# A change to a kernel

A Trainium2 kernel in raw Bass. Each change is traced through the code before it is run; then its result is given, and at the end why.

## The inputs

From the reference program:

~~~python
kernel_name = 'mk_perceiver_d1_seqx_r4_2d76fa'
~~~

The reference program's inputs, by name, type and shape:

~~~text
x: float32 [64, 32, 256]
ctx_1024: float32 [64, 257, 256]
L0_xattn_w_q: float32 [256, 1024]
L0_xattn_w_k: float32 [256, 1024]
L0_xattn_w_v: float32 [256, 1024]
L0_xattn_w_o: float32 [1024, 256]
L0_attn_Wq: float32 [256, 256]
L0_attn_Wk: float32 [256, 256]
L0_attn_Wv: float32 [256, 256]
L0_attn_Wo: float32 [256, 256]
L0_attn_bo: float32 [256]
L0_ffn_w_gate: float32 [704, 256]
L0_ffn_w_up: float32 [704, 256]
L0_ffn_w_down: float32 [256, 704]
~~~

## The kernel

This version passes the check below. Parts that the changes do not touch are left out, as marked.

~~~python
from contextlib import ExitStack
import concourse.bass as bass
from concourse import mybir
P = 128
ALU = mybir.AluOpType
ACT = mybir.ActivationFunctionType
F32 = mybir.dt.float32
U32 = mybir.dt.uint32
AX_X = mybir.AxisListType.X
LN_EPS = 1e-5
MASK_ADD = -10000.0
NEG_HUGE = -3.0e38
# ... lines 13 to 19 left out
class Chain:
    def __init__(self, eng, sem, per_tile):
        self.eng, self.sem, self.per_tile = eng, sem, per_tile
    def begin(self, tile):
        self.base, self.n = tile * self.per_tile, 0
    def __call__(self, ins):
        self.n += 1
        assert self.n <= self.per_tile
        ins.then_inc(self.sem, 1)
        self.eng.wait_ge(self.sem, self.base + self.n)
    def later(self, ins):
        self.n += 1
        ins.then_inc(self.sem, 1)
    def sync(self):
        self.eng.wait_ge(self.sem, self.base + self.n)
    def end(self):
        assert self.n == self.per_tile, (self.n, self.per_tile)
def perceiver_layer(nc, x, ctx_1024, xw_q, xw_k, xw_v, xw_o, sw_q, sw_k, sw_v, sw_o, sb_o,
                    w_gate, w_up, w_down, out):
    B, SQ, D = x.shape
    SK = ctx_1024.shape[1]
    XI = xw_q.shape[1]
    F = w_gate.shape[0]
    H = 16
    XD, SD = XI // H, D // H
    N = B * SQ
    T = N // P
    BT = P // SQ
    KD = D // P
    XP = XI // P
    FC = -(-F // P)
    FR = F - (FC - 1) * P
    NB, FB = D // QBLK, F // QBLK
    HG = P // SQ
    KC = -(-SK // P)
    KR = SK - (KC - 1) * P
    HT = P // SD
    with ExitStack() as ctx:
        def sb(name, shape, dt=F32):
# ... lines 59 to 66 stand in the diff
        y_scratch = nc.dram_tensor("y_scratch", (N, D), F32, kind="Internal").ap()
        ident = sb("ident", [P, P])
        xwq = sb("xwq", [P, KD, XI])
        xwk = sb("xwk", [P, KD, XI])
        xwv = sb("xwv", [P, KD, XI])
        xwo = sb("xwo", [P, XP, D])
# ... lines 73 to 76 left out
        wdT = sb("wdT", [P, FC, D])
# ... lines 78 to 82 left out
        NBLK = 2 * FC * NB + KD * FB
# ... lines 84 to 91 left out
        w_gate_at, w_up_at, w_down_at = 0, FC * D, 2 * FC * D
        SLAB = BT * SK * D // P
# ... lines 94 to 103 left out
        with ExitStack() as st1:
            def psb(name, shape, dt=F32):
                return st1.enter_context(nc.sbuf_tensor("x_" + name, shape, dt))
# ... lines 107 to 110 left out
            xcT = psb("xcT", [P, 2 * KD, P])
            qT = psb("qT", [P, XP, P])
            kb = psb("k_blocks", [P, XP, BT, 2, SQ])
# ... lines 114 to 121 stand in the diff
            pair_rows = psb("pair_rows", [P, 2])
            q_red, q_top = psb("q_red", [P, XP]), psb("q_top", [P, XP])
            c_red = psb("c_red", [P, 1])
            tops = psb("tops", [P, 2])
            tops_all = psb("tops_all", [P, 2])
            reach = psb("reach", [P, XP])
# ... lines 128 to 141 left out
            s_k, s_kc, s_kca = sem("k_projected"), sem("k_blocks_dve_ready"), sem("k_blocks_act_ready")
            s_v, s_vc = sem("v_projected"), sem("v_ready")
            s_s, s_sh, s_e, s_p = sem("scores"), sem("shifted"), sem("exp_ready"), sem("probsT_ready")
            s_o, s_oc = sem("out_ready"), sem("oT_ready")
            s_y, s_x1 = sem("y_projected"), sem("x1_ready")
            s_sl, s_slu, s_qu = sem("slab_loaded"), sem("slab_watched"), sem("queries_watched")
            s_d, s_dc = sem("softmax_steps"), sem("slab_steps")
# ... lines 149 to 153 left out
            ctx_heads = ctx_1024.rearrange("(t f) s d -> f s t d", f=BT)
            ctx_slabs = ctx_1024.rearrange("b s d -> (b s d)").rearrange("(t p n) -> p t n", t=T, p=P)
            with nc.Block() as block:
                @block.sync
                def _(sp):
                    def load_rows(part):
                        t0, t1 = PARTS[part]
                        sp.dma_start(xall[:, t0:t1, :], x_dram[:, t0:t1, :]).then_inc(s_x[part], 16)
                        for f in range(BT):
# ... lines 163 to 174 left out
                    load_weight(xwo, xw_o, s_ow)
# ... lines 176 to 178 left out
                    for at, w in ((w_gate_at, w_gate), (w_up_at, w_up)):
                        dst = w_raw[:, at:at + FC * D].rearrange("p (c d) -> p c d", c=FC)
                        sp.dma_start(dst[:, 0:FC - 1, :],
                                     w[0:(FC - 1) * P, :].rearrange("(c p) d -> p c d", p=P)).then_inc(s_w, 16)
                        sp.dma_start(dst[0:FR, FC - 1, :], w[(FC - 1) * P:F, :]).then_inc(s_w, 16)
# ... lines 184 to 193 left out
                def _(pool):
                    def masks():
# ... lines 196 to 198 left out
                        for g in range(HG):
                            rows = slice(g * SQ, (g + 1) * SQ)
# ... lines 201 to 205 left out
                        pool.sem_inc(s_const_ready, 1)
                    def blanks():
# ... lines 208 to 211 left out
                        nc.gpsimd.memset(w_raw[FR:P, w_up_at + (FC - 1) * D:w_up_at + FC * D], 0.0)\
# ... lines 213 to 215 left out
                        nc.gpsimd.memset(wdT[:, FC - 1, :], 0.0)
                        step(nc.gpsimd.memset(causal[:], 0.0))
                        for g in range(HG):
                            rows = slice(g * SQ, (g + 1) * SQ)
                            step(nc.gpsimd.affine_select(out=causal[rows, :], in_=causal[rows, :],
# ... lines 221 to 226 left out
                    step = Chain(pool, s_const, 8 + 2 * HG + 2)
# ... lines 228 to 242 left out
                    pool.sem_inc(s_topsall, 1)
                @block.tensor
                def _(pe):
                    def turn(t):
                        pe.wait_ge(s_xn, t + 1)
                        pe.wait_ge(s_cn, t + 1)
                        for k in range(KD):
                            nc.tensor.transpose(bank[1][:, k * P:(k + 1) * P], xn[:, k * P:(k + 1) * P], ident[:])
                        for k in range(KD):
                            last = nc.tensor.transpose(bank[1][:, (KD + k) * P:(KD + k + 1) * P],
                                                       c_now[:, k * P:(k + 1) * P], ident[:])
                        last.then_inc(s_t, 1)
                    def project_q(t):
                        if not (isinstance(t, int) and t == 0):
                            pe.wait_ge(s_x1, t)
                        for j in range(XP):
                            for k in range(KD):
                                last = nc.tensor.matmul(bank67[:, j // 4, (j % 4) * P:(j % 4 + 1) * P],
# ... lines 261 to 263 left out
                    def project_k(t):
                        pe.wait_ge(s_tc, t + 1)
                        for j in range(XP):
                            for k in range(KD):
                                last = nc.tensor.matmul(bank[2 + j // 4][:, (j % 4) * P:(j % 4 + 1) * P],
# ... lines 269 to 271 left out
                    def scores(t):
                        pe.wait_ge(s_qc, t + 1)
                        pe.wait_ge(s_kc, t + 1)
                        pe.wait_ge(s_kca, t + 1)
                        for j in range(XP):
                            for b in range(BT):
                                last = nc.tensor.matmul(bank[0][b * SQ:(b + 1) * SQ, j * 2 * SQ:(j + 1) * 2 * SQ],
                                                        qT[:, j, b * SQ:(b + 1) * SQ],
                                                        kb[:, j, b].rearrange("p h k -> p (h k)"),
                                                        start=True, stop=True, tile_position=(0, b * SQ))
                        last.then_inc(s_s, 1)
                    def project_v(t, last_o):
                        if last_o is not None:
                            pe.wait_ge(s_oc, last_o)
                        for half in range(2):
                            for k in range(KD):
                                last = nc.tensor.matmul(bank45[:, half, :], xcT[:, KD + k, :],
# ... lines 289 to 308 stand in the diff
                    pe.wait_ge(s_kw, 16)
                    project_k(0)
                    pe.wait_ge(s_qw, 16)
                    project_q(0)
                    pe.wait_ge(s_wabs, 2)
                    for j in range(XP):
                        last = nc.tensor.matmul(bank[1][:, j:j + 1], wk_abs[:, 0, j * P:(j + 1) * P], ones[:, 0:1],
                                                start=True, stop=True)
                    last.then_inc(s_col, 1)
                    scores(0)
                    pe.wait_ge(s_vw, 16)
                    project_v(0, None)
                    pe.wait_ge(s_colc, 1)
                    turn(1)
                    pe.wait_ge(s_ow, 16)
# ... lines 324 to 341 stand in the diff
                    pe.wait_ge(s_x1, T)
                    output(T - 1)
                @block.scalar
                def _(act):
                    def turned(src):
                        return src.rearrange("p (k n) -> p k n", n=P)
                    def copy_xc(t):
                        act.wait_ge(s_t, t + 1)
                        nc.scalar.copy(xcT[:], turned(bank[1][:])).then_inc(s_tc, 1)
                    def copy_q(t):
                        act.wait_ge(s_q, t + 1)
                        act.wait_ge(s_qu, t + 1)
                        nc.scalar.copy(qT[:].rearrange("p (a j) n -> p a (j n)", a=2), bank67[:]).then_inc(s_qc, 1)
                    def exp(t):
                        act.wait_ge(s_sh, t + 1)
                        nc.scalar.activation(pr[:], pr[:], ACT.Exp).then_inc(s_e, 1)
                    def copy_v(t):
                        act.wait_ge(s_v, t + 1)
# ... lines 360 to 366 stand in the diff
                    def spread_k(t):
                        act.wait_ge(s_k, t + 1)
                        for i in range(2):
                            rows = slice(i * XD, (i + 1) * XD)
                            last = nc.scalar.copy(kb[rows, 4:8, :, i, :].rearrange("p j b k -> p (j b) k"),
                                                  bank[3][rows, :].rearrange("p (n k) -> p n k", k=SQ))
                        last.then_inc(s_kca, 1)
                    act.wait_ge(s_c[0], 16 * BT)
# ... lines 375 to 379 left out
                    act.wait_ge(s_c[1], 16 * BT)
# ... lines 381 to 392 left out
                    act.wait_ge(s_c[2], 16 * BT)
# ... lines 394 to 408 left out
                def _(dve):
                    def tile_of(buf, t):
                        return buf[:, bass.ds(t, 1), :].rearrange("p o d -> p (o d)")
                    def normalise(t):
                        nc.vector.tensor_scalar(xn[:], tile_of(xall, t), mv[:, bass.ds(t, 1), 0:1].rearrange(
                            "p o e -> p (o e)"), rstd[:, bass.ds(t, 1)], ALU.subtract, ALU.mult).then_inc(s_xn, 1)
                    def spread_k(t):
                        dve.wait_ge(s_k, t + 1)
                        for i in range(2):
                            rows = slice(i * XD, (i + 1) * XD)
                            last = nc.vector.tensor_copy(kb[rows, 0:4, :, i, :].rearrange("p j b k -> p (j b) k"),
                                                         bank[2][rows, :].rearrange("p (n k) -> p n k", k=SQ))
                        last.then_inc(s_kc, 1)
                    def softmax_shift(t):
                        dve.wait_ge(s_s, t + 1)
                        step(nc.vector.scalar_tensor_tensor(
                            out=pr[:], in0=bank[0][:].rearrange("p (h k) -> p h k", h=H), scalar=XD ** -0.5,
                            in1=key_mask[:, 0:SQ].unsqueeze(1).to_broadcast([P, H, SQ]),
                            op0=ALU.mult, op1=ALU.add))
                        step(nc.vector.tensor_reduce(pm[:], pr[:], AX_X, ALU.max))
                        nc.vector.tensor_tensor(pr[:], pr[:], pm[:].unsqueeze(2).to_broadcast([P, H, SQ]),
# ... lines 430 to 444 left out
                    def softmax_divide(t):
                        dve.wait_ge(s_e, t + 1)
                        step(nc.vector.tensor_reduce(psum_[:], pr[:], AX_X, ALU.add))
                        step(nc.vector.reciprocal(pinv[:], psum_[:]))
# ... lines 449 to 458 stand in the diff
                                                ALU.add).then_inc(s_x1, 1)
                    def row_statistics(part):
                        t0, t1 = PARTS[part]
# ... lines 462 to 468 left out
                        start(nc.vector.tensor_scalar(ve[:, t0:t1], mv[:, t0:t1, 1], LN_EPS, None, ALU.add))
                        dve.sem_inc(s_ve, 1)
                    def tile_step(t, residual, context, rows, spread, slice_):
# ... lines 472 to 480 left out
                        if rows:
                            dve.wait_ge(s_t, t + 2)
                            normalise(t + 2)
                        if spread:
                            spread_k(t + 1)
                        if slice_:
# ... lines 487 to 493 stand in the diff
                    dve.sem_inc(s_qu, 1)
                    nc.vector.memset(kb[:], 0.0).then_inc(s_blank, 1)
                    nc.vector.memset(q_top[:], 0.0)
                    start.begin(0)
# ... lines 498 to 504 stand in the diff
                    dve.wait_ge(s_wabs, 1)
                    nc.vector.tensor_tensor(wk_abs[:, 0, :], wk_abs[:, 0, :], wk_abs[:, 1, :], ALU.add)\
                        .then_inc(s_wabs, 1)
# ... lines 508 to 510 left out
                    nc.vector.tensor_copy(reach[:], bank[1][:, 0:XP]).then_inc(s_colc, 1)
# ... lines 512 to 532 left out
                    fin = Chain(dve, s_fin, 4)
                    fin.begin(0)
                    fin(nc.vector.tensor_tensor(reach[:], reach[:], q_top[:], ALU.mult))
                    dve.sem_inc(s_reach, 1)
# ... lines 537 to 539 left out
                    fin(nc.vector.tensor_reduce(tops[0:XP, 1:2], bank[0][0:XP, 0:2], AX_X, ALU.max))
                    dve.sem_inc(s_tops, 1)
                    dve.wait_ge(s_topsall, 1)
                    fin(nc.vector.tensor_scalar(twice[:], tops_all[:, 0:1], tops_all[:, 1:2], 2.0 * XD ** -0.5,
# ... lines 544 to 547 left out
        with ExitStack() as st1:
            def psb(name, shape, dt=F32):
                return st1.enter_context(nc.sbuf_tensor("g_" + name, shape, dt))
# ... lines 551 to 567 left out
            qz = psb("q_padded", [P, H, SQ])
            kT = psb("kT", [P, XP, SK])
            v = psb("v", [P, KC, XI])
            sc = psb("scores", [P, 2, SK])
            neg_max = psb("neg_max", [P, H // HG])
            esum = psb("exp_sum", [P, H // HG])
            einv = psb("exp_inv", [P, H // HG])
            pT = psb("probsT", [P, 2, KC, P])
            oT = psb("oT", [P, XP, SQ])
# ... lines 577 to 587 left out
            s_p = sem("g_probs_ready")
# ... lines 589 to 591 left out
            s_oc = sem("g_oT_ready")
# ... lines 593 to 604 left out
            with nc.Block() as block:
                @block.sync
                def _(sp):
                    with failed(sp):
                        sp.dma_start(xall[:], x_dram).then_inc(s_xl, 16)
                        sp.sem_inc(s_yd, 16)
# ... lines 611 to 629 left out
                def _(pe):
                    with failed(pe):
# ... lines 632 to 640 left out
                        pe.sem_inc(s_ct, 1)
                        with pe.Fori(0, B) as b:
# ... lines 643 to 658 left out
                            for n in range(NKV):
                                if n >= 2:
                                    pe.wait_ge(s_kvc, b * NKV + n)
                                for k in range(KD):
# ... lines 663 to 665 left out
                                    else:
                                        c, half = divmod(n - XP, 2)
# ... lines 668 to 675 left out
                            def scores(g):
                                for r in range(HG):
                                    h = g * HG + r
                                    last = nc.tensor.matmul(bank[1 + g % 2][r * SQ:(r + 1) * SQ, 0:SK], qz[:, h, :],
                                                            kT[:, h // 2, :], start=True, stop=True,
                                                            tile_position=(0, r * SQ))
                                last.then_inc(s_s, 1)
                            scores(0)
                            for g in range(G):
                                if g + 1 < G:
                                    scores(g + 1)
                                pe.wait_ge(s_p, b * G + g + 1)
# ... lines 688 to 693 left out
                                for r in range(HG):
                                    h = g * HG + r
                                    half = (h % 2) * XD
# ... lines 697 to 703 left out
                            pe.wait_ge(s_oc, b + 1)
# ... lines 705 to 710 left out
                def _(act):
                    with failed(act):
# ... lines 713 to 717 left out
                        act.sem_inc(s_kvc, 1)
                        act.sem_inc(s_yc, 1)
                        with act.Fori(0, B) as b:
                            act.wait_ge(s_ct, b + 2)
                            nc.scalar.copy(ctxT[:], keys[:, :, 0:SK]).then_inc(s_cc, 1)
                            for n in range(NKV):
                                act.wait_ge(s_kv, b * NKV + n + 1)
                                if n < XP:
                                    nc.scalar.copy(kT[:, n, :], bank45[:, n % 2, 0:SK]).then_inc(s_kvc, 1)
                                else:
                                    c, half = divmod(n - XP, 2)
                                    m = crows(c)
                                    nc.scalar.copy(v[0:m, c, half * VH:(half + 1) * VH],
                                                   bank45[0:m, n % 2, 0:VH]).then_inc(s_kvc, 1)
# ... lines 732 to 742 left out
                            nc.scalar.copy(oT[:], bank67[:, 0, 0:XP * SQ].rearrange("p (j q) -> p j q", j=XP))\
                                .then_inc(s_oc, 1)
                            act.wait_ge(s_y, b + 1)
                            act.wait_ge(s_yd, 16 * b + 16)
                            nc.scalar.copy(y[:], bank67[0:SQ, 1, 0:D]).then_inc(s_yc, 1)
                @block.vector
                def _(dve):
                    with failed(dve):
# ... lines 751 to 759 left out
                        nc.vector.tensor_scalar(ve[:], mv[:, :, 1], LN_EPS, None, ALU.add).then_inc(s_ve, 1)
# ... lines 761 to 770 left out
                        with dve.Fori(0, B) as b:
                            step.begin(b)
                            dve.wait_ge(s_q, b + 1)
                            for half in range(2):
                                rows = slice(half * XD, (half + 1) * XD)
                                nc.vector.tensor_copy(
                                    qz[rows, :, :].rearrange("p (j o) q -> p o j q", o=2)[:, half],
                                    bank[0][rows, 0:XP * SQ].rearrange("p (j q) -> p j q", j=XP)).then_inc(s_qc, 1)
                            for g in range(G):
# ... lines 780 to 789 left out
                                dve.sem_inc(s_p, 1)
                            step.end()
                        dve.wait_ge(s_yl, 16)
                        nc.vector.tensor_tensor(xall[:].rearrange("p t d -> p (t d)"),
                                                xall[:].rearrange("p t d -> p (t d)"),
                                                xnT[:].rearrange("p k n -> p (k n)"), ALU.add).then_inc(s_x1, 1)
                        dve.wait_ge(s_x1, 1)
        with ExitStack() as st2:
            def psb(name, shape, dt=F32):
                return st2.enter_context(nc.sbuf_tensor(name, shape, dt))
# ... lines 800 to 804 left out
            a_kb = psb("a_kblocks", [P, KD, BT, HT, SQ])
            a_v = psb("a_v", [P, H, SD + 1])
            a_s = psb("a_s", [P, H, SQ])
            a_sT = psb("a_sT", [P, H, SQ])
            a_m = psb("a_m", [P, H])
            a_inv = psb("a_inv", [P, H])
# ... lines 811 to 826 left out
            f_hqT = psb("f_hqT", [P, FC, P])
            f_out = psb("f_out", [P, D])
# ... lines 829 to 832 left out
            s_n_xt, s_n_xc = sem("n_xn_turned"), sem("n_xnT_ready")
            s_a_qk, s_a_qc, s_a_kb = sem("a_qk_projected"), sem("a_qT_ready"), sem("a_kblocks_ready")
            s_a_v, s_a_vc = sem("a_v_projected"), sem("a_v_ready")
            s_a_s, s_a_sh, s_a_e = sem("a_scores"), sem("a_shifted"), sem("a_exp_ready")
# ... lines 837 to 846 left out
            s_f_g, s_f_u, s_f_th, s_f_h = sem("f_gate"), sem("f_up"), sem("f_tanh_ready"), sem("f_hidden_ready")
            s_f_hq, s_f_ht, s_f_hc = sem("f_hq_ready"), sem("f_hq_turned"), sem("f_hqT_ready")
            s_f_d, s_f_out, s_stored = sem("f_down"), sem("f_out_ready"), sem("out_stored")
# ... lines 850 to 859 left out
            wt_bank = (bank45[:, 0, :], bank45[:, 1, :], bank67[:, 0, :])
            groups = []
            for at, dst in ((w_gate_at, wgT), (w_up_at, wuT)):
                for k in range(KD):
                    for c0, c1 in ((0, 4), (4, FC)):
# ... lines 865 to 867 left out
            for c0 in range(0, FC, 2):
                for rows, cs in ((P, [c for c in (c0, c0 + 1) if F - c * P >= P]),
                                 (FR, [c for c in (c0, c0 + 1) if F - c * P < P])):
                    if cs:
                        groups.append(([(w_down_at + k * F + c * P, rows, P, (i * KD + k) * P)
                                        for i, c in enumerate(cs) for k in range(KD)], rows, len(cs) * D,
# ... lines 874 to 885 stand in the diff
                    sp.sem_inc(s_stored, 16)
                    with sp.Fori(0, T) as t:
                        sp.wait_ge(s_f_out, t + 2)
                        sp.dma_start(out_dram[:, bass.ds(t, 1), :].rearrange("p o d -> p (o d)"),
                                     f_out[:]).then_inc(s_stored, 16)
                    sp.wait_ge(s_stored, 16 * T + 16)
                @block.gpsimd
                def _(pool):
# ... lines 894 to 896 left out
                    def rescale_x(t):
                        pool.wait_ge(s_f_xr, t + 1)
                        if not (isinstance(t, int) and t == 0):
# ... lines 900 to 909 left out
                    def residual(t):
                        pool.wait_ge(s_x2, t + 1)
                        nc.gpsimd.tensor_tensor(a_res[:], xall[:, bass.ds(t, 1), :].rearrange("p o d -> p (o d)"),
                                                bo_rows[:], ALU.add).then_inc(s_a_res, 1)
                    def step(t, project, attend, norm, gate, down):
                        if norm:
                            root(f_ve, f_rstd, s_f_ve, s_f_rstd, t - 1)
                        if attend:
                            pool.wait_ge(s_clear, 2)
                            residual(t)
                        if norm:
                            rescale_x(t - 1)
                    roots(0)
                    nc.gpsimd.memset(a_v[:], 1.0).then_inc(s_clear, 1)
                    nc.gpsimd.memset(f_hqT[:], 0.0).then_inc(s_clear, 1)
# ... lines 925 to 927 left out
                def _(pe):
                    def turn_weights(first):
                        if first + per_step >= len(groups):
                            pe.wait_ge(s_wq, T - W0)
                        for n, (parts, rows, width, dst) in list(enumerate(groups))[first:first + per_step]:
                            if n >= len(wt_bank):
                                pe.wait_ge(s_wtc, n + 1 - len(wt_bank))
                            for src, m, r, col in parts:
# ... lines 936 to 944 stand in the diff
                            for b in range(BT):
                                last = nc.tensor.matmul(bank[2][b * SQ:(b + 1) * SQ, j * HT * SQ:(j + 1) * HT * SQ],
                                                        a_qT[:, j, b * SQ:(b + 1) * SQ],
# ... lines 948 to 960 stand in the diff
                        pe.wait_ge(s_n_xn, t + 1)
                        for k in range(KD):
# ... lines 963 to 976 stand in the diff
                        if projected:
                            pe.wait_ge(s_a_vc, t + 3)
                        else:
                            pe.wait_ge(s_f_h, t)
                        pe.wait_ge(s_f_xq, t + 1)
                        for k in range(KD):
# ... lines 983 to 992 stand in the diff
                                    last = nc.tensor.matmul(dst[:, c0 // 512, 0:c1 - c0], f_xqT[:, k, :],
                                                            w[:, k, c0:c1], start=(k == 0), stop=(k == KD - 1))
                            last.then_inc(done, 1)
                    def values(t):
# ... lines 997 to 999 left out
                        pe.sem_inc(s_a_begun, 1)
                        for h in range(H):
                            for b in range(BT):
                                rows = slice(b * SQ, (b + 1) * SQ)
                                last = nc.tensor.matmul(bank[1][rows, h * (SD + 1):(h + 1) * (SD + 1)],
                                                        a_sT[rows, h, :], a_v[rows, h, :], start=True, stop=True,
                                                        tile_position=(b * SQ, b * SQ))
                        last.then_inc(s_a_o, 1)
                    def project_qk(t):
                        pe.wait_ge(s_n_xc, t + 1)
                        for c, (w, j) in enumerate(((swq, 0), (swq, 1), (swk, 0), (swk, 1))):
                            for k in range(KD):
                                last = nc.tensor.matmul(bank[3][:, c * P:(c + 1) * P], w[:, k, j * P:(j + 1) * P],
                                                        n_xnT[:, k, :], start=(k == 0), stop=(k == KD - 1))
                        last.then_inc(s_a_qk, 1)
                    def project_v(t, hidden):
                        if hidden is not None:
                            pe.wait_ge(s_f_h, hidden)
                        for k in range(KD):
                            last = nc.tensor.matmul(bank67[:, 1, D:2 * D], n_xnT[:, k, :], swv[:, k, :],
                                                    start=(k == 0), stop=(k == KD - 1))
                        last.then_inc(s_a_v, 1)
                    def turn_o(t):
                        pe.wait_ge(s_a_oc, t + 1)
                        for k in range(KD):
                            last = nc.tensor.transpose(bank[0][:, k * P:(k + 1) * P], a_o[:, k * P:(k + 1) * P],
                                                       ident[:])
                        last.then_inc(s_a_ot, 1)
                    def output(t):
                        pe.wait_ge(s_a_otc, t + 1)
                        for k in range(KD):
                            last = nc.tensor.matmul(bank[1][:, 0:D], a_oT[:, k, :], swo[:, k, :],
                                                    start=(k == 0), stop=(k == KD - 1))
# ... lines 1033 to 1062 stand in the diff
                            turn_o(t)
                    steps(pe, step)
                @block.scalar
                def _(act):
                    def copy_weights(first):
                        for n, (parts, rows, width, dst) in list(enumerate(groups))[first:first + per_step]:
                            act.wait_ge(s_wt, n + 1)
                            nc.scalar.copy(dst, wt_bank[n % len(wt_bank)][0:rows, 0:width]).then_inc(s_wtc, 1)
                    def turned(src, n):
# ... lines 1072 to 1081 stand in the diff
                    def exp(t):
                        act.wait_ge(s_a_sh, t + 1)
                        nc.scalar.activation(a_s[:], a_s[:], ACT.Exp).then_inc(s_a_e, 1)
                    def copy_xq(t):
                        act.wait_ge(s_f_xt, t + 1)
                        nc.scalar.copy(f_xqT[:], turned(bank67[:, 1, :], KD)).then_inc(s_f_xc, 1)
                    def tanh(t):
                        act.wait_ge(s_f_g, t + 1)
                        nc.scalar.activation(f_th[:], bank45[:].rearrange("p a n -> p (a n)")[:, 0:F], ACT.Tanh,
# ... lines 1091 to 1094 left out
                    def copy_qk(t):
                        act.wait_ge(s_a_qk, t + 1)
                        nc.scalar.copy(a_qT[:], turned(bank[3][:, :], KD)).then_inc(s_a_qc, 1)
                        for h in range(HT):
                            last = nc.scalar.activation(
                                a_kb[:, :, :, h, :], bank[3][:, KD * P:].rearrange("p (j b k) -> p j b k", j=KD, b=BT),
                                ACT.Copy, scale=head_rows[:, h:h + 1])
                        last.then_inc(s_a_kb, 1)
                    def copy_v(t):
                        act.wait_ge(s_a_v, t + 1)
                        nc.scalar.copy(a_v[:, :, 0:SD], bank67[:, 1, D:2 * D].rearrange("p (h d) -> p h d", h=H))\
                            .then_inc(s_a_vc, 1)
                    def copy_oT(t):
                        act.wait_ge(s_a_ot, t + 1)
                        nc.scalar.copy(a_oT[:], turned(bank[0][:, :], KD)).then_inc(s_a_otc, 1)
                    def step(t, project, attend, norm, gate, down):
                        if gate:
# ... lines 1112 to 1119 stand in the diff
                            copy_xn(t + 1)
                        if attend:
                            exp(t)
                        if gate and attend:
# ... lines 1124 to 1129 stand in the diff
                            grid(f_hn[:], f_grid[:], s_f_hs, s_f_hg, t - 2)
                        if project and not attend:
                            act.wait_ge(s_clear, 2)
                        if project:
                            copy_v(t + 1)
                        if attend:
                            copy_oT(t)
                    steps(act, step)
                @block.vector
                def _(dve):
                    dve.sem_inc(s_x2, 1)
                    dve.sem_inc(s_f_out, 1)
                    a_step = Chain(dve, s_a, A_STEPS)
                    x_step = Chain(dve, s_fx, X_STEPS)
                    f_step = Chain(dve, s_f, F_STEPS)
                    def tile_of(t):
                        return xall[:, bass.ds(t, 1), :].rearrange("p o d -> p (o d)")
                    def blocks(a):
                        return a.rearrange("p (n e) -> p n e", e=QBLK)
                    def normalise_n(t):
                        nc.vector.tensor_scalar(n_xn[:], tile_of(t),
                                                n_mv[:, bass.ds(t, 1), 0:1].rearrange("p o e -> p (o e)"),
                                                n_rstd[:, bass.ds(t, 1)], ALU.subtract, ALU.mult).then_inc(s_n_xn, 1)
# ... lines 1153 to 1159 stand in the diff
                            dve.wait_ge(s_a_s, t + 1)
                            a_step.later(nc.vector.scalar_tensor_tensor(
                                out=a_s[:], in0=bank[2][:].rearrange("p (h k) -> p h k", h=H), scalar=D ** -0.5,
                                in1=causal[:].unsqueeze(1).to_broadcast([P, H, SQ]), op0=ALU.mult, op1=ALU.add))
                        if project and attend:
                            dve.wait_ge(s_n_xt, t + 1)
                            normalise_n(t + 1)
                        if attend:
                            a_step.sync()
                            a_step.later(nc.vector.tensor_reduce(a_m[:], a_s[:], AX_X, ALU.max))
                        if norm:
# ... lines 1171 to 1173 left out
                            x_step.later(nc.vector.tensor_tensor(tile_of(t - 1), bank[1][:, 0:D], a_res[:], ALU.add))
                        if attend:
                            a_step.sync()
                            nc.vector.tensor_tensor(a_s[:], a_s[:], a_m[:].unsqueeze(2).to_broadcast([P, H, SQ]),
                                                    ALU.subtract).then_inc(s_a_sh, 1)
                        if norm:
                            x_step.sync()
                            dve.sem_inc(s_x2, 1)
                            x_step(nc.vector.bn_stats(f_stats[:], tile_of(t - 1)))
                            dve.sem_inc(s_f_st, 1)
                            x_step(nc.vector.bn_aggr(f_mv[:], f_stats[:]))
                            nc.vector.tensor_scalar(f_ve[:], f_mv[:, 1:2], LN_EPS, None, ALU.add).then_inc(s_f_ve, 1)
                        if attend:
                            dve.wait_ge(s_a_e, t + 1)
                            nc.vector.transpose(a_sT[:], a_s[:]).then_inc(s_a_st, 1)
                        if norm:
                            if gate:
                                dve.wait_ge(s_f_xq, t - 1)
                            dve.wait_ge(s_f_rstd, t)
                            x_step(nc.vector.tensor_scalar(f_xn[:], tile_of(t - 1), f_mv[:, 0:1], f_rstd[:],
# ... lines 1194 to 1197 left out
                        if gate:
                            f_step.begin(t - 2)
                            dve.wait_ge(s_f_th, t - 1)
                            f_step.later(nc.vector.scalar_tensor_tensor(
                                out=f_h[:], in0=f_th[:], scalar=1.0,
                                in1=bank45[:].rearrange("p a n -> p (a n)")[:, 0:F], op0=ALU.add, op1=ALU.mult))
                        if norm:
                            dve.wait_ge(s_f_xg, t)
                            to_grid(nc, x_step, f_xn[:], f_grid_x[:])
                        if gate:
                            f_step.sync()
                            dve.wait_ge(s_f_u, t - 1)
                            f_step.later(nc.vector.scalar_tensor_tensor(
                                out=f_h[:], in0=f_h[:], scalar=0.5,
                                in1=bank67[:].rearrange("p a n -> p (a n)")[:, 0:F], op0=ALU.mult, op1=ALU.mult))
                        if norm:
                            from_grid(nc, x_step, f_xn[:], f_grid_x[:])
                        if gate:
                            f_step.sync()
                            dve.sem_inc(s_f_h, 1)
                            f_step.later(nc.vector.tensor_reduce(f_amax[:], blocks(f_h[:]), AX_X, ALU.max,
                                                                 apply_absolute_value=True))
                        if norm:
                            x_step.sync()
                            dve.sem_inc(s_f_xr, 1)
                            x_step.end()
                        if gate:
# ... lines 1225 to 1228 left out
                        if attend:
                            dve.wait_ge(s_a_o, t + 1)
                            heads = bank[1][:, 0:H * (SD + 1)].rearrange("p (h d) -> p h d", h=H)
                            a_step(nc.vector.reciprocal(a_inv[:].unsqueeze(2), heads[:, :, SD:SD + 1]))
                            nc.vector.tensor_tensor(a_o[:].rearrange("p (h d) -> p h d", h=H), heads[:, :, 0:SD],
                                                    a_inv[:].unsqueeze(2).to_broadcast([P, H, SD]),
# ... lines 1235 to 1250 left out
                    for t0, t1 in N_PARTS:
# ... lines 1252 to 1258 left out
                        dve.sem_inc(s_n_ve, 1)
# ... lines 1260 to 1267 left out
    step(nc.vector.tensor_reduce(amax, w, AX_X, ALU.max, apply_absolute_value=True))
# ... lines 1269 to 1281 left out
    step.later(nc.vector.scalar_tensor_tensor(out=xn, in0=xn, scalar=BELOW_ONE, in1=p2, op0=ALU.mult, op1=ALU.add))
# ... lines 1283 to 1290 left out
    step.later(nc.vector.scalar_tensor_tensor(out=xn, in0=square, scalar=GRID_BASE, in1=xn,
                                              op0=ALU.add, op1=ALU.subtract))
def from_grid(nc, step, xn, square):
    step.sync()
    step.later(nc.vector.scalar_tensor_tensor(out=xn, in0=square, scalar=GRID_BASE, in1=xn,
                                              op0=ALU.add, op1=ALU.subtract))
# ... lines 1297 to 1326 left out
~~~

## The check

Each version is built for the chip and then run in the instruction-level simulator with its race detector on. The run must end, and the outputs must be finite and agree with the reference within bounds. A version can fail by a data race, a semaphore race, a deadlock, NaN or inf, wrong values, a read of memory that it has not written, or a refusal by the build. The simulator fills memory that was never written with NaN and refuses most reads of bytes that still belong to an earlier tile.

## Change 1, to the kernel above

~~~diff
--- before.py
+++ after.py
@@ -59,8 +59,10 @@
             return ctx.enter_context(nc.sbuf_tensor(name, shape, dt))
         def sem(name):
             return ctx.enter_context(nc.semaphore(name))
-        bank = [ctx.enter_context(nc.psum_tensor(f"bank{i}", [P, 512], F32)) for i in range(4)]
-        bank45 = ctx.enter_context(nc.psum_tensor("bank45", [P, 2, 512], F32))
+        bank = [ctx.enter_context(nc.psum_tensor(f"bank{i}", [P, 512], F32)) for i in range(2)]
+        bank2345 = ctx.enter_context(nc.psum_tensor("bank2345", [P, 4, 512], F32))
+        bank += [bank2345[:, 0, :], bank2345[:, 1, :]]
+        bank45 = bank2345[:, 2:4, :]
         bank67 = ctx.enter_context(nc.psum_tensor("bank67", [P, 2, 512], F32))
         x_dram = x.rearrange("b s d -> (b s) d").rearrange("(t p) d -> p t d", p=P)
         out_dram = out.rearrange("b s d -> (b s) d").rearrange("(t p) d -> p t d", p=P)
@@ -114,8 +116,8 @@
             v = psb("v", [P, XI])
             pr = psb("probs", [P, H, SQ])
             pm, psum_, pinv = psb("pmax", [P, H]), psb("psum", [P, H]), psb("pinv", [P, H])
-            pT = psb("probsT", [P, H, P])
-            oT = psb("oT", [P, XP, P])
+            pT = psb("probsT", [P, H, SQ])
+            oT = psb("oT", [P, XP, BT, SQ])
             slab = psb("ctx_slab", [P, SLAB])
             wk_abs = psb("wk_abs", [P, KD, XI])
             ones = psb("ones", [P, 2])
@@ -289,20 +291,25 @@
                                                         xwv[:, k, half * 512:(half + 1) * 512],
                                                         start=(k == 0), stop=(k == KD - 1))
                         last.then_inc(s_v, 1)
-                    def weigh(t):
+                    def weigh(t, spread):
                         pe.wait_ge(s_p, t + 1)
                         pe.wait_ge(s_vc, t + 1)
+                        if spread is not None:
+                            pe.wait_ge(s_kc, spread + 1)
+                            pe.wait_ge(s_kca, spread + 1)
                         for h in range(H):
                             j, half = h // 2, (h % 2) * XD
-                            last = nc.tensor.matmul(bank45[half:half + XD, j // 4, (j % 4) * P:(j % 4 + 1) * P],
-                                                    v[:, h * XD:(h + 1) * XD], pT[:, h, :],
-                                                    start=True, stop=True, tile_position=(0, half))
+                            for b in range(BT):
+                                rows = slice(b * SQ, (b + 1) * SQ)
+                                last = nc.tensor.matmul(bank2345[half:half + XD, b, j * SQ:(j + 1) * SQ],
+                                                        v[rows, h * XD:(h + 1) * XD], pT[rows, h, :],
+                                                        start=True, stop=True, tile_position=(b * SQ, half))
                         last.then_inc(s_o, 1)
                     def output(t):
                         pe.wait_ge(s_oc, t + 1)
                         for j in range(XP):
-                            last = nc.tensor.matmul(bank67[:, 0, 0:D], oT[:, j, :], xwo[:, j, :],
-                                                    start=(j == 0), stop=(j == XP - 1))
+                            last = nc.tensor.matmul(bank67[:, 0, 0:D], oT[:, j].rearrange("p b q -> p (b q)"),
+                                                    xwo[:, j, :], start=(j == 0), stop=(j == XP - 1))
                         last.then_inc(s_y, 1)
                     pe.wait_ge(s_const_ready, 1)
                     turn(0)
@@ -324,18 +331,18 @@
                     with pe.Fori(0, T - 2) as t:
                         project_k(t + 1)
                         project_q(t + 1)
-                        weigh(t)
+                        weigh(t, t + 1)
                         scores(t + 1)
                         project_v(t + 1, t + 1)
                         turn(t + 2)
                         output(t)
                     project_k(T - 1)
                     project_q(T - 1)
-                    weigh(T - 2)
+                    weigh(T - 2, T - 1)
                     scores(T - 1)
                     project_v(T - 1, T - 1)
                     output(T - 2)
-                    weigh(T - 1)
+                    weigh(T - 1, None)
                     pe.wait_ge(s_reach, 1)
                     nc.tensor.matmul(bank[0][0:XP, 0:2], reach[:], pair_rows[:], start=True, stop=True)\
                         .then_inc(s_hb, 1)
@@ -360,7 +367,9 @@
                         nc.scalar.copy(v[:].rearrange("p (a n) -> p a n", a=2), bank45[:]).then_inc(s_vc, 1)
                     def copy_o(t):
                         act.wait_ge(s_o, t + 1)
-                        nc.scalar.copy(oT[:].rearrange("p (a j) n -> p a (j n)", a=2), bank45[:]).then_inc(s_oc, 1)
+                        nc.scalar.copy(oT[:].rearrange("p j b q -> p b j q"),
+                                       bank2345[:, :, 0:XP * SQ].rearrange("p b (j q) -> p b j q", q=SQ))\
+                            .then_inc(s_oc, 1)
                     def copy_keys(t):
                         nc.scalar.copy(c_now[:], crows[:, bass.ds(t, 1), :].rearrange("p o d -> p (o d)"))\
                             .then_inc(s_cn, 1)
@@ -449,10 +458,7 @@
                         step(nc.vector.tensor_tensor(pr[:], pr[:], pinv[:].unsqueeze(2).to_broadcast([P, H, SQ]),
                                                      ALU.mult))
                     def turn_probs():
-                        for b in range(BT):
-                            rows = slice(b * SQ, (b + 1) * SQ)
-                            step(nc.vector.transpose(pT[rows, :, rows], pr[rows, :, :]))
-                        dve.sem_inc(s_p, 1)
+                        nc.vector.transpose(pT[:], pr[:]).then_inc(s_p, 1)
                     def add_residual(t):
                         dve.wait_ge(s_y, t + 1)
                         nc.vector.tensor_tensor(tile_of(xall, t), bank67[:, 0, 0:D], tile_of(xall, t),
@@ -487,7 +493,7 @@
                             weight_slice(w_step, t - W0)
                         step.end()
                     start = Chain(dve, s_ln, 3 * len(PARTS))
-                    step = Chain(dve, s_d, 2 + 1 + 3 + BT)
+                    step = Chain(dve, s_d, 2 + 1 + 3)
                     slab_step = Chain(dve, s_dc, 1)
                     w_step = Chain(dve, s_dw, 9)
                     dve.sem_inc(s_x1, 1)
@@ -498,7 +504,6 @@
                     row_statistics(0)
                     dve.wait_ge(s_rstd, 1)
                     normalise(0)
-                    nc.vector.memset(pT[:], 0.0)
                     dve.wait_ge(s_kw, 16)
                     nc.vector.tensor_scalar(wk_abs[:].bitcast(U32), xwk[:].bitcast(U32), 0x7FFFFFFF, None,
                                             ALU.bitwise_and).then_inc(s_wabs, 1)
@@ -874,12 +879,8 @@
                                        wdT[0:rows, cs[0]:cs[-1] + 1, :].rearrange("p c d -> p (c d)")))
             assert w_down_at < (T - 1 - W0) * WS
             per_step = -(-len(groups) // 3)
-            def h_bank(t, half):
-                if isinstance(t, int) and t == T - 3:
-                    return bank[2][:, D:2 * D] if half else bank[3][:, :]
-                if isinstance(t, int) and t == T - 2:
-                    return bank[half][:, :]
-                return bank45[:, half, :]
+            h_bank = (bank[2], bank[0][:, 2 * P:])
+            down_bank = bank45[:, 1, 2 * P:2 * P + D]
             with nc.Block() as block:
                 @block.sync
                 def _(sp):
@@ -936,9 +937,7 @@
                                 last = nc.tensor.transpose(wt_bank[n % len(wt_bank)][0:m, col:col + r],
                                                            w_raw[0:r, src:src + m], ident[0:r, 0:r])
                             last.then_inc(s_wt, 1)
-                    def scores(t, added):
-                        if added is not None:
-                            pe.wait_ge(s_f_out, added)
+                    def scores(t):
                         pe.wait_ge(s_a_kb, t + 1)
                         pe.wait_ge(s_a_qc, t + 1)
                         for j in range(KD):
@@ -948,13 +947,13 @@
                                                         a_kb[:, j, b].rearrange("p h k -> p (h k)"),
                                                         start=True, stop=True, tile_position=(0, b * SQ))
                         last.then_inc(s_a_s, 1)
-                    def turn_h(t):
-                        if isinstance(t, int) and t == T - 3:
-                            pe.wait_ge(s_f_out, t + 1)
+                    def turn_h(t, shifted):
+                        if shifted is not None:
+                            pe.wait_ge(s_a_sh, shifted)
                         pe.wait_ge(s_f_hq, t + 1)
                         for c in range(FC):
                             m = P if c < FC - 1 else FR
-                            last = nc.tensor.transpose(h_bank(t, c // 4)[0:m, (c % 4) * P:(c % 4 + 1) * P],
+                            last = nc.tensor.transpose(h_bank[c // 4][0:m, (c % 4) * P:(c % 4 + 1) * P],
                                                        f_hq[:, c * P:c * P + m], ident[:])
                         last.then_inc(s_f_ht, 1)
                     def turn_xn(t):
@@ -963,14 +962,11 @@
                             last = nc.tensor.transpose(bank[0][:, k * P:(k + 1) * P], n_xn[:, k * P:(k + 1) * P],
                                                        ident[:])
                         last.then_inc(s_n_xt, 1)
-                    def down_product(t, shifted):
+                    def down_product(t):
                         pe.wait_ge(s_f_hc, t + 1)
-                        if shifted is not None:
-                            pe.wait_ge(s_a_sh, shifted)
-                        else:
-                            pe.wait_ge(s_f_out, t + 1)
+                        pe.wait_ge(s_f_out, t + 1)
                         for c in range(FC):
-                            last = nc.tensor.matmul(bank[2][:, 0:D], f_hqT[:, c, :], wdT[:, c, :],
+                            last = nc.tensor.matmul(down_bank, f_hqT[:, c, :], wdT[:, c, :],
                                                     start=(c == 0), stop=(c == FC - 1))
                         last.then_inc(s_f_d, 1)
                     def turn_xq(t, projected):
@@ -983,10 +979,10 @@
                             last = nc.tensor.transpose(bank67[:, 1, k * P:(k + 1) * P], f_xq[:, k * P:(k + 1) * P],
                                                        ident[:])
                         last.then_inc(s_f_xt, 1)
-                    def gate_up(t, copied):
+                    def gate_up(t):
                         pe.wait_ge(s_f_xc, t + 1)
-                        if copied is not None:
-                            pe.wait_ge(s_f_hc, copied)
+                        if not (isinstance(t, int) and t == 0):
+                            pe.wait_ge(s_f_h, t)
                         for w, dst, done in ((wgT, bank45, s_f_g), (wuT, bank67, s_f_u)):
                             for k in range(KD):
                                 for c0, c1 in ((0, 512), (512, F)):
@@ -1033,30 +1029,25 @@
                         last.then_inc(s_a_y, 1)
                     def step(t, project, attend, norm, gate, down):
                         if attend:
-                            scores(t, t - 2 if down else None)
+                            scores(t)
                         if gate:
                             turn_xq(t - 2, attend)
-                        late_gate = gate and not attend
-                        if norm and not attend:
-                            output(t - 1)
-                        if down and not late_gate:
-                            turn_h(t - 3)
-                        if norm and attend:
+                        if norm:
                             output(t - 1)
                         if project and not gate:
                             turn_weights((t + 1) * per_step)
                         if project:
                             turn_xn(t + 1)
                         if gate:
-                            gate_up(t - 2, t - 2 if down and not late_gate else None)
-                        if late_gate:
-                            turn_h(t - 3)
+                            gate_up(t - 2)
+                        if down:
+                            turn_h(t - 3, t + 1 if attend else None)
                         if project:
                             project_qk(t + 1)
                         if attend:
                             values(t)
                         if down:
-                            down_product(t - 3, t + 1 if attend else None)
+                            down_product(t - 3)
                         if project:
                             project_v(t + 1, t - 1 if gate else None)
                         if attend:
@@ -1072,10 +1063,10 @@
                         return src.rearrange("p (k n) -> p k n", n=P)[:, 0:n, :]
                     def copy_h(t):
                         act.wait_ge(s_f_ht, t + 1)
-                        nc.scalar.copy(f_hqT[0:FR, FC - 1, :], h_bank(t, 1)[0:FR, (FC - 5) * P:(FC - 4) * P])
+                        nc.scalar.copy(f_hqT[0:FR, FC - 1, :], h_bank[1][0:FR, (FC - 5) * P:(FC - 4) * P])
                         if FC > 5:
-                            nc.scalar.copy(f_hqT[:, 4:FC - 1, :], turned(h_bank(t, 1), FC - 5))
-                        nc.scalar.copy(f_hqT[:, 0:4, :], turned(h_bank(t, 0), 4)).then_inc(s_f_hc, 1)
+                            nc.scalar.copy(f_hqT[:, 4:FC - 1, :], turned(h_bank[1], FC - 5))
+                        nc.scalar.copy(f_hqT[:, 0:4, :], turned(h_bank[0][:, :], 4)).then_inc(s_f_hc, 1)
                     def copy_xn(t):
                         act.wait_ge(s_n_xt, t + 1)
                         nc.scalar.copy(n_xnT[:], turned(bank[0][:, :], KD)).then_inc(s_n_xc, 1)
@@ -1112,8 +1103,6 @@
                             copy_xq(t - 2)
                         if gate and not attend:
                             tanh(t - 2)
-                        if down:
-                            copy_h(t - 3)
                         if project and not gate:
                             copy_weights((t + 1) * per_step)
                         if project:
@@ -1124,6 +1113,8 @@
                             tanh(t - 2)
                         if norm:
                             grid(f_xn[:], f_grid_x[:], s_f_xs, s_f_xg, t - 1)
+                        if down:
+                            copy_h(t - 3)
                         if project:
                             copy_qk(t + 1)
                         if gate:
@@ -1153,7 +1144,7 @@
                     def add_out(t):
                         dve.wait_ge(s_f_d, t + 1)
                         dve.wait_ge(s_stored, 16 * t + 16)
-                        nc.vector.tensor_tensor(f_out[:], bank[2][:, 0:D], tile_of(t), ALU.add).then_inc(s_f_out, 1)
+                        nc.vector.tensor_tensor(f_out[:], down_bank, tile_of(t), ALU.add).then_inc(s_f_out, 1)
                     def step(t, project, attend, norm, gate, down):
                         if attend:
                             a_step.begin(t)
~~~

### Trace

1. The hunks in order:
 - `bank2345` becomes one four-bank tensor; `bank[2]`, `bank[3]` and `bank45` become views of it.
 - `pT` shrinks to `[P, H, SQ]` and `oT` becomes `[P, XP, BT, SQ]`.
 - `weigh` gains `spread` with waits on `s_kc` and `s_kca`, and splits each head into BT row tiles; `output` reads the reshaped `oT`.
 - The three `weigh` calls pass `t + 1`, `T - 1` and `None`.
 - `copy_o` reads four banks.
 - `turn_probs` is one transpose carrying `s_p`; the chain length loses BT; the memset of `pT` goes.
 - `h_bank` becomes `(bank[2], bank[0][:, 2 * P:])`; `down_bank` becomes bank 5, columns 256 on.
 - `scores`, `turn_h`, `down_product` and `gate_up` change their waits.
 - The PE step puts `turn_h` after `gate_up`; the ACT step puts `copy_h` after `grid`.
 - `add_out` reads `down_bank`.

2. Sizes. The two halves of 512 in `project_v` give XI = 1024, so XD = 64 and XP = 8. `bank[1]` holds 2·KD blocks of 128 columns, and the four weight pairs of `project_qk` use j = 0, 1, so KD = 2 and D = 256. The blockwise transpose now feeds 32-row tiles, so SQ = 32 and BT = 4. The old `bank[2][:, D:2 * D]` had to hold chunks 4 to FC-1, so FC is at most 6 and F at most 768. Gate therefore uses bank 4 in full and bank 5 columns 0 to F-512, at most 256.

3. `weigh` arithmetic. For h = 3, j = 1 and half = 64: lhsT is `v[rows, 192:256]` (K = 32, M = 64), rhs is `pT[rows, 3, :]`, and the output is partitions 64 to 127, bank 2 + b, columns 32 to 63. Tile position (b·32, 64) matches the start partitions. Each row tile b has its own bank, so the row-tile collision in the Trainium skill's PSUM page does not arise. All have `start=True` and none accumulates. `copy_o` permutes (b, j, q) to (j, b, q), and `output` reads column b·32 + q, the token order. Values hold.

4. Do stale bits or bytes reach `pT`? `nc.vector.transpose(pT[:], pr[:])` writes all of `pT`, in 32×32 blocks, so block b of head h lands on its own partitions. The dropped memset served the off-diagonal zeros, which no longer exist. The overwrite of `pT` for t follows `s_s >= t + 1`, and `scores(t)` follows `weigh(t - 1)` on PE. The chain now counts 6 per tile with the four steps removed, and `s_p` is attached to the transpose itself.

5. Banks 2 and 3 in the first block: `weigh(t, t + 1)` waits `s_kc >= t + 2` and `s_kca >= t + 2`, so both readers of `project_k(t + 1)` are done. Its next writer, `project_k(t + 2)`, follows `project_v(t + 1, t + 1)`, which waits `s_oc >= t + 1`, the end of `copy_o(t)`. Could the new wait make a cycle? Only if ACT issues `copy_o(t)` before its `spread_k(t + 1)`; that order is in left-out lines, so nothing is claimed.

6. Bank 2 in the last block: `scores(t)` writes it, DVE reads it, and the shift increments `s_a_sh`. `turn_h(t - 3, t + 1)` waits for that. `copy_h` then reads, and `down_product` waits `s_f_hc >= t - 2` before PE reaches the next `scores`. This bank is ordered.

7. Bank 0 is now shared: columns 0 to 255 for `turn_xn` and `turn_o`, columns 256 on for `turn_h`. Take step t = 5. PE issues `turn_xn(6)`, `gate_up(3)`, `turn_h(2, 6)`. ACT's `copy_xn(6)` reads bank 0 after `s_n_xt >= 7`. What makes `turn_h(2)` follow that read?
 - `gate_up(3)` waits `s_f_xc >= 4`, from `copy_xq(3)`, which ACT issues before `copy_xn`, and `s_f_h >= 3`, from an earlier step.
 - `turn_h` waits `s_a_sh >= 6`, which follows `scores(5)` and DVE work with no printed dependence on `copy_xn(6)`, and `s_f_hq >= 3`, from older hidden work.
 - The wait that would do it, `s_n_xc >= 7`, sits in `project_qk(6)`, after `turn_h`.
 So a PE write and an ACT read meet in bank 0, all quadrants, with no semaphore between them. Columns differ, but the PSUM page says a collision goes by bank × quadrant and disjoint columns still collide. The eight gate and up matmuls in between only make overlap unlikely in time; they are not an order.

8. Bank 5: `down_product(2)` writes columns 256 to 511 while the gate values of tile 3 lie in columns 0 to F-512. The ACT reader `tanh(3)` comes before `copy_h(2)` on ACT, and `s_f_hc >= 3` covers it. The DVE reader is `in1=bank45[:]...[:, 0:F]` after `s_f_th >= 4`. Does PE wait for it? `down_product` waits `s_f_hc >= 3` and `s_f_out >= 3`. ACT's `grid` before `copy_h` presumably waits on `s_f_xs`; at most that reflects norm work DVE issues before this read. The increment following the read is `s_f_h`, and PE waits for that count only in `project_v(6, 4)`, after `down_product`. The three unseen lines opening `values` could hold another wait; none printed closes the pair. This is a second same-bank pair.

9. Is bank order kept in the passing code, as a gauge? `project_v` waits `s_f_h` before writing `bank67[:, 1, D:2 * D]`, although `f_h` reads only columns below 256 of that bank. The removed `turn_h` wait on `s_f_out` guarded `bank[2][:, D:2 * D]` against `add_out` on `0:D`. Both waits serve disjoint columns of one bank. The new layout has no such wait in steps 7 and 8.

10. The other bank-5 reader: `add_out` of step t-1 against `gate_up` of step t. In steady steps `turn_xn(t + 1)` waits for `normalise_n(t + 1)`, which DVE issues in step t after the earlier `add_out`. In step T + 1 there is no `turn_xn`, so `gate_up(T - 1)` has only `s_f_h`, `s_f_xq` and `s_f_xc`. The position of `add_out` is left out, so this pair stays open.

11. Deadlock in the last block: ACT's `tanh(t - 2)` needs `gate_up`, now before `turn_h`; `copy_h` needs `turn_h`; `copy_qk` needs `project_qk`. PE and ACT follow the same order, so no cycle is seen.

12. Weighing. Arithmetic and byte-level reuse hold, so wrong values and NaN are unlikely. The `weigh` wait leaves a small hang risk through unseen ACT order. Ranked first is the bank conflict of step 7, present in each step that both projects and has a down product, followed by step 8. The forecast is a data race on a PSUM bank; the remaining doubt is whether same-bank accesses to disjoint columns are flagged when they do not overlap in simulated time.

Verdict before the run: it fails with a data race (chance of passing: 36 in 100).

### Result

The version failed with a data race.

~~~text
PsumBankConflict: PSUM bank conflict (core 0): PE WRITE(bank0) and the earlier Activation READ(bank0) both use PSUM bank 0, partitions 0-31, and nothing orders them: the earlier instruction is Activation instruction #197 and engine PE is only synchronized with Activation instructions through #196.
Prior Instruction I-2787 : ACT TensorCopy wait:S[n_xn_turned]>=R[Activation_tmp_2784] out=[dt.float32@n_xnT_set:[[256, 128], [1, 256]]] in=[dt.float32@bank0_set:[[512, 128], [1, 256]]]  update:S[n_xnT_ready]++1
Current Instruction I-2385 :  PE Matmult out=[dt.float32@bank0_set+256:[[512, 128], [1, 128]]] in=[dt.float32@ident_set:[[128, 128], [1, 128]], dt.float32@f_hq_set+512:[[704, 128], [1, 128]]] start_tensor_calc=True stop_tensor_calc=True is_transpose=True tile_size=(128, 128) tile_position=(0, 0) 
~~~

## Trying a fix

Step 7 found this fault: `I-2787` is `copy_xn` reading bank 0, columns 0 to 255; `I-2385` is chunk 4 of `turn_h` writing from column 256. PE knows ACT through #196, the read is #197. Steps 8 and 10 name two bank-5 pairs of the same kind; all three need waits.

~~~diff
--- before.py
+++ after.py
@@ -948,5 +948,7 @@
                                                         start=True, stop=True, tile_position=(0, b * SQ))
                         last.then_inc(s_a_s, 1)
-                    def turn_h(t, shifted):
+                    def turn_h(t, shifted, copied):
+                        if copied is not None:
+                            pe.wait_ge(s_n_xc, copied)
                         if shifted is not None:
                             pe.wait_ge(s_a_sh, shifted)
@@ -963,5 +965,7 @@
                                                        ident[:])
                         last.then_inc(s_n_xt, 1)
-                    def down_product(t):
+                    def down_product(t, hidden):
+                        if hidden is not None:
+                            pe.wait_ge(s_f_h, hidden)
                         pe.wait_ge(s_f_hc, t + 1)
                         pe.wait_ge(s_f_out, t + 1)
@@ -984,4 +988,5 @@
                         if not (isinstance(t, int) and t == 0):
                             pe.wait_ge(s_f_h, t)
+                            pe.wait_ge(s_f_out, t)
                         for w, dst, done in ((wgT, bank45, s_f_g), (wuT, bank67, s_f_u)):
                             for k in range(KD):
@@ -1042,5 +1047,5 @@
                             gate_up(t - 2)
                         if down:
-                            turn_h(t - 3, t + 1 if attend else None)
+                            turn_h(t - 3, t + 1 if attend else None, t + 2 if project else None)
                         if project:
                             project_qk(t + 1)
@@ -1048,5 +1053,5 @@
                             values(t)
                         if down:
-                            down_product(t - 3)
+                            down_product(t - 3, t - 1 if gate else None)
                         if project:
                             project_v(t + 1, t - 1 if gate else None)
~~~

`turn_h` now follows `copy_xn`, which ACT issues before `copy_h` and `copy_qk`, so no cycle. `down_product` follows the DVE gate read. `gate_up` waits for the earlier `add_out` at the count the removed `scores` wait used, which held before. The main risk is the unseen place of `add_out`: if DVE issues it before the gate read, the new `s_f_h` wait deadlocks. It likely stands near the end of the step, so a pass is expected. Chance of passing: 80 in 100.

The patched version passed the check.

The pass agrees with the `s_n_xc` wait as the cure: of the new waits only it stands before `turn_h` and follows `copy_xn` of the same step. No hunk was tested alone and the patched version was not run on a chip. The wait also orders chunks 0 to 3, which touch only bank 2, after `copy_xn`. "all three need waits" goes beyond the run: step 10 leaves its pair open, resting on `add_out`'s unseen place, and step 8 depends on unseen `values` lines. The deadlock feared from that place did not occur.

## Why change 1 failed

The deciding rule is that two engines' accesses to one PSUM bank and quadrant need an order even at disjoint columns; the Trainium skill's PSUM page keys collisions so. Before the change, steady hidden turns used `bank45`, and bank 0 served only tile `T - 2`, in a step without `turn_xn`. On a chip an overlap raises `PSUM_COLLISION` and spoils reads; nothing excluded it, though whether timing produces it was not run.

The trace in hindsight. Step 7 decided it, and its eight gate and up matmuls recount correctly.

Step 8 has a false detail: "The increment following the read is `s_f_h`". The read itself increments `s_f` through `f_step.later`. No printed PE line waits for `s_f`, so the missing printed order stands. Nor is `project_v(6, 4)` the only wait for that count of `s_f_h`: `gate_up(4)` waits for it too, one step later and so also after `down_product(2)`. The failing run stopped earlier, so this pair was never shown as a fault; the patched version orders it with `pe.wait_ge(s_f_h, hidden)`.

Step 10's open pair is closed by `pe.wait_ge(s_f_out, t)` in `gate_up`. Whether it was a live fault rests on left-out lines. The step names only step T + 1, but steps T - 1 and T also have a `gate_up` and no `turn_xn`.

Step 5's hang doubt rested on left-out ACT order, and the patched version passes without touching `weigh`. Its "Only if" was too narrow: ACT or DVE waiting, before its own `spread_k(t + 1)`, for any PE work issued from `weigh(t)` on would close the same cycle.

On step 12's doubt, the run shows that unordered accesses to disjoint columns of one bank are flagged. The message names the missing order and gives no times, so it does not show whether the two overlapped in simulated time.

To carry over. When a change moves a matmul or transpose output into spare columns of a PSUM bank already in use, list every other engine's access to that bank in the quadrants that the output touches. For each, find either a wait before the moved write in PE order that follows the access, or a wait before the access that follows the write. Disjoint columns do not replace that wait.
